# A change to a kernel

A Trainium2 kernel in raw Bass. Each change is traced through the code before it is run; then its result is given, and at the end why.

## The inputs

From the reference program:

~~~python
kernel_name = 'mk_seq_preln_d1_jaxref_r8_c5e590'
~~~

The reference program's inputs, by name, type and shape:

~~~text
L0_attn_x: float32 [8, 256, 256]
L0_attn_wq: float32 [256, 16, 128]
L0_attn_wk: float32 [256, 16, 128]
L0_attn_wv: float32 [256, 16, 128]
L0_attn_wo: float32 [16, 128, 256]
L0_ffn_gate_w: float32 [8, 256]
L0_ffn_w1: float32 [8, 256, 176]
L0_ffn_w3: float32 [8, 256, 176]
L0_ffn_w2: float32 [8, 176, 256]
L0_ffn_sw1: float32 [256, 352]
L0_ffn_sw3: float32 [256, 352]
L0_ffn_sw2: float32 [352, 256]
~~~

## The kernel

This version passes the check below. Parts that the changes do not touch are left out, as marked.

~~~python
from contextlib import ExitStack
import itertools
import numpy as np
import concourse.bass as bass
from concourse import mybir
F32 = mybir.dt.float32
F32R = mybir.dt.float32r
I32 = mybir.dt.int32
ALU = mybir.AluOpType
ACT = mybir.ActivationFunctionType
AX = mybir.AxisListType
P = 128
B, S, D = 8, 256, 256
N, H = 16, 128
DC = D // P
ST = S // P
G, GH = 4, 4
GW = GH * H
NT = B * ST
E, I = 8, 176
SI = 2 * I
UW = 2 * I
EPS = 1e-5
MASKED = -1e30
SCALE = float(H) ** -0.5
# ... lines 26 to 31 left out
GE = 3 * DC * GW
# ... lines 33 to 36 left out
TOP = 2
# ... lines 38 to 43 left out
NF = (TOP * SEQS * S - E * (P - 1) + P - 1) // P
# ... lines 45 to 49 left out
ESLOTS, NEAR = 12, 4
# ... lines 51 to 55 left out
def build(nc, x, wq, wk, wv, wo, gate_w, w1, w3, w2, sw1, sw3, sw2, cos_t, sin_t, mask_t, ident_t,
          order_t, base_t, own_t, route_t, plan_t, zero_t, out):
    ctx = ExitStack()
    with ctx:
        def sb(name, shape, dt=F32):
            return ctx.enter_context(nc.sbuf_tensor(name, shape, dt))
        def sem(name):
            return ctx.enter_context(nc.semaphore(name))
        resid = sb("resid", [P, NT, D])
        stage = sb("stage", [P, NSTAGE, CH])
        whl = [sb(f"w_{b}", [P, G * GE + N * D], F32R) for b in ("hi", "lo")]
        ident = sb("ident", [P, P])
        xn = sb("xn", [P, ST, D])
        xnt_all = [sb(f"xnt_{b}", [P, DC * S], F32R) for b in ("hi", "lo")]
        work = sb("work", [P, 2816])
        vbuf = [[sb(f"v_{b}{a}", [P, GW], F32R) for b in ("hi", "lo")] for a in range(2)]
        v_late = [sb(f"v_late{a}", [P, GW]) for a in range(2)]
# ... lines 73 to 95 left out
        pick = sb("pick", [P, TOP, ST * E])
        member = sb("member", [P, ST * E], F32R)
        prod = sb("prod", [P, 2, TOP, ST * E])
        red = sb("red", [P, 2, TOP, ST])
        slot = sb("slot", [P, TOP, ST], I32)
        own = sb("own", [P, ST])
# ... lines 102 to 110 stand in the diff
        def wos(b):
            return whl[b][:, G * GE:].rearrange("p (n d) -> p n d", n=N)
        xnt = [t[:, :].rearrange("p (c s) -> p c s", c=DC) for t in xnt_all]
        rope_cos = work[:, 0:1024].rearrange("p (a c s) -> p a c s", a=2, c=2)
        rope_sin = work[:, 1024:2048].rearrange("p (a c s) -> p a c s", a=2, c=2)
        roped = rope_cos
        prob = [work[:, 2048 + 384 * a:2432 + 384 * a] for a in range(2)]
        US = 2 * DC * UW
        ups_s = [whl[0][:, b * US:(b + 1) * US].rearrange("p (u c m) -> p u c m", u=2, c=DC) for b in range(2)]
        d0 = 2 * US
        DE = 4 * D
        downs_e = whl[0][:, d0:d0 + E * DE].rearrange("p (e k m) -> p e k m", e=E, k=2)
        UE = 2 * DC * UW
        ups_e = [whl[1][:, 0:E * UE].rearrange("p (e b c m) -> p b e c m", e=E, b=2, c=DC)[:, b] for b in range(2)]
        ends = (d0 + E * DE, E * UE)
        downs_s = [whl[b][:, ends[b]:ends[b] + SB * D].rearrange("p (n d) -> p n d", n=SB) for b in range(2)]
        assert max(ends) + SB * D <= G * GE
        back = [whl[1][:, t * TOP * D:(t + 1) * TOP * D].bitcast(F32) for t in range(NT)]
        assert NT * TOP * D <= E * UE
        above, later, sooner = (xn[:, :, :].rearrange("p t d -> p (t d)")[:, a * ST * E * E:(a + 1) * ST * E * E].rearrange(
            "p (t i j) -> p t i j", t=ST, i=E) for a in range(3))
        th = xn[:, 1, D // 2:D // 2 + NT]
        wtop = xn[:, 1, D // 2 + NT:D // 2 + 3 * NT].rearrange("p (c t) -> p c t", c=TOP)
        before, behind = (route[:, a * E * E:(a + 1) * E * E].rearrange("p (i j) -> p i j", i=E) for a in range(2))
# ... lines 135 to 143 left out
        act_s = [[t[:, 0:SB * P].rearrange("p (k m) -> p k m", k=SB) for t in two] for two in vbuf]
        acts_e = work[:, 2048:2048 + 4 * P].rearrange("p (a m) -> p a m", a=2)
        far = G * GE
        assert (ESLOTS - NEAR) * RW <= N * D
        x_slot = [stage_all[:, n * RW:(n + 1) * RW] for n in range(NEAR)]
        x_slot += [whl[1][:, far + n * RW:far + (n + 1) * RW].bitcast(F32) for n in range(ESLOTS - NEAR)]
# ... lines 150 to 160 left out
        plan_room = (xn[:, :, :].rearrange("p t d -> p (t d)"), work[:, 1024:1728])
        xs_d = nc.dram_tensor("rows_by_expert", (XROWS, RW), F32, kind="Internal").ap()
        res_d = nc.dram_tensor("results_by_token", (PAIRS + E * (S + P), D), F32, kind="Internal").ap()
        w_d = nc.dram_tensor("weights_split", (2, P, G * GE), F32, kind="Internal").ap()
        xt_d = nc.dram_tensor("rows_transposed", (B, P, ST * D), F32, kind="Internal").ap()
        bank = [ctx.enter_context(nc.psum_tensor(f"bank{a}", [P, 512], F32)) for a in range(8)]
        def cut(a, inner):
            return bank[a][:, :].rearrange("p (a b) -> p a b", b=inner)
        p_qk = [cut(0, S), cut(1, S)]
        p_v = bank[2]
# ... lines 171 to 175 left out
        p_gate = [bank[a][:, 0:ST * E].rearrange("p (t e) -> p t e", t=ST) for a in (4, 3, 7)]
        p_rank = [bank[a][:, 0:ST * E] for a in (3, 4, 7)]
        p_total = [bank[a][:, ST * E:ST * E + E] for a in (3, 4, 7)]
        def p_us(t, u):
            return bank[((0, 1), (2, 3), (4, 5))[t][u] if t < S1 else 1 - u]
        p_ue = [bank[0], bank[1]]
        p_as = [cut(2, P), cut(3, P)]
        p_yy = [bank[4], bank[5]]
# ... lines 184 to 198 left out
        kept = [sem(f"kept{a}") for a in range(2)]
        ups_in = sem("ups_in")
        downs_in = sem("downs_in")
        experts_in = sem("experts_in")
        stats_done = sem("stats_done")
        mv_done = sem("mv_done")
# ... lines 205 to 210 stand in the diff
        resid_done = sem("resid_done")
        v_ps = sem("v_ps")
        v_hi = sem("v_hi")
        v_lo = sem("v_lo")
        qk_ps = sem("qk_ps")
        rope_mul = sem("rope_mul")
# ... lines 217 to 284 left out
        came = [sem(f"came{a}") for a in range(NT)]
        fin_first = sem("fin_first")
        fin_done = sem("fin_done")
        fin_last = sem("fin_last")
        stored = sem("stored")
        pieces = []
# ... lines 291 to 297 stand in the diff
            for who in range(2):
# ... lines 299 to 344 stand in the diff
            pair = len(kept_at) % 2
            parts = [stage[:, RAW + 2 * pair + b, :].bitcast(F32R)[:, 0:width] for b in range(2)]
            add_piece(loads, [(lambda t: t[:, 0:width], parts[0], parts[1])])
            kept_at.append([(stage[0:r, RAW + 2 * pair + b, at:at + n], w_d[a, q:q + r, to:to + n])
                            for b, at, n, r, a, q, to in places])
        for u in range(2):
# ... lines 351 to 353 left out
        for n in range(0, SB, 2):
            loads, places = [], []
            for k in range(min(2, SB - n)):
                r = min(P, SI - (n + k) * P)
                loads.append((lambda t, r=r, k=k: t[0:r, k * D:(k + 1) * D], sw2[(n + k) * P:(n + k) * P + r, :]))
                places += [(b, k * D, D, r, b, 0, ends[b] + (n + k) * D) for b in range(2)]
            add_kept(loads, len(loads) * D, places)
        for e in range(E):
# ... lines 362 to 365 left out
            loads, places = [], []
            for k, r in ((0, P), (1, E_TAIL)):
                loads.append((lambda t, r=r, k=k: t[0:r, k * D:(k + 1) * D], w2[e][k * P:k * P + r, :]))
                places += [(b, k * D, D, r, 0, 0, d0 + e * DE + (2 * k + b) * D) for b in range(2)]
            places.append((0, D, D, E_TAIL, 0, 64, d0 + e * DE + 2 * D))
            add_kept(loads, 2 * D, places)
# ... lines 372 to 379 left out
        for n, (loads, _) in enumerate(pieces):
            total[slot_of(n)] += 16 * len(loads)
            staged_count.append(total[slot_of(n)])
        FIRST, LAST = 0, B - 1
        def split_schedule():
            heads = [(FIRST, h) for h in range(10) for _ in range(2)]
            heads += [(b, h) for b in range(1, LAST) for h in (0, 2, 4, 8, 10)]
            assert len(heads) == NP - EARLY
            plan = {}
            for n, where in enumerate(heads, EARLY):
                plan.setdefault(where, []).append(n)
# ... lines 391 to 397 left out
        def rope_sum(eng, h):
            a = h % 2
            eng.tensor_tensor(roped[:, a], rope_cos[:, a], rope_sin[:, a], ALU.add).then_inc(rope_add, 1)
        block = ctx.enter_context(nc.Block())
        @block.sync
        def _(sp):
            x_t = x.rearrange("b (t p) d -> p (b t) d", p=P)
            sp.dma_start(resid[:, 0:ST, :], x_t[:, 0:ST, :]).then_inc(x_in, 16)
            sp.dma_start(ident[:, :], ident_t).then_inc(ident_in, 16)
            def rows_in(t):
# ... lines 408 to 410 left out
                src = xt_d[t // ST][:, t % ST * D:(t % ST + 1) * D].rearrange("p (c s) -> p c s", c=DC)
                sp.dma_start(xs_slot[t % XSLOTS], src).then_inc(xs_in[t % XSLOTS], 16)
            cleared_parts = []
            def clear(k, half):
# ... lines 415 to 419 left out
                cleared_parts.append((k, half))
            def piece_in(n):
# ... lines 422 to 424 left out
                for view, src in pieces[n][0]:
                    sp.dma_start(view(stage[:, slot_of(n), :]), src).then_inc(staged[slot_of(n)], 16)
            for n in range(NATT):
                piece_in(n)
                if n == 2:
                    for dst, src in ((cosn, cos_t), (sinn, sin_t)):
                        sp.dma_start(dst[:, :], src).then_inc(tables_in, 16)
# ... lines 432 to 446 left out
            for lo, hi, part in ((E_TAIL, 64, 2), (E_TAIL, P, 3), (64 + E_TAIL, P, 2)):
                there = w_d[0, lo:hi, d0:d0 + E * DE].rearrange("p (e m) -> p e m", e=E)[:, :, part * D:(part + 1) * D]
                sp.dma_start(there, zero_t[0:(hi - lo) * E, 0:D].rearrange("(p e) d -> p e d", e=E)).then_inc(blank, 16)
            def keep(k):
                sp.wait_ge(w_lo[1], lo_count(NATT + k + 1, 1))
                for part, there in kept_at[k]:
                    sp.dma_start(there, part).then_inc(kept[k % 2], 16)
# ... lines 454 to 468 left out
            def free(g):
                sp.wait_ge(qk_ps, LAST * N + (g + 1) * GH)
                sp.wait_ge(v_ps, LAST * 2 * G + 2 * (g + 1))
            def part_in(a, lo, hi, done):
                sp.dma_start(whl[a][:, lo:hi].bitcast(F32), w_d[a, :, lo:hi]).then_inc(done, 16)
# ... lines 474 to 476 left out
            def tile_in(j):
# ... lines 478 to 481 left out
                at = first_tiles[0:1, 1, j:j + 1] if j < NF else late_tiles[0:1, 1, j - NF:j - NF + 1]
                row = nc.values_load(at, engines=(mybir.EngineType.SP,), min_val=0,
                                     max_val=XROWS - P, skip_runtime_bounds_check_because="a tile of the list")
                sp.dma_start(x_slot[j % ESLOTS], xs_d[bass.ds(row, P), :]).then_inc(x_got[j % ESLOTS], 16)
            for g in range(G):
# ... lines 487 to 491 left out
                if g == G - 1:
                    sp.wait_ge(rope_mul, B * N)
# ... lines 494 to 522 left out
            def result_in(t):
                src = res_d[t * TOP * P:(t + 1) * TOP * P, :].rearrange("(p c) d -> p (c d)", c=TOP)
                sp.dma_start(back[t], src).then_inc(came[t], 16)
# ... lines 526 to 543 left out
        def _(pe):
            def three(out, lhs, rhs, start, stop, more=False):
                for n, (a, b) in enumerate(((1, 0), (0, 0), (0, 1))):
                    mm = pe.matmul(out, lhs[a], rhs[b], start=start and n == 0, stop=stop and n == 2,
                                   skip_group_check=more)
                return mm
            def transpose_xn(b):
                pe.wait_ge(xn_done, b + 1)
                for c in range(DC):
                    for t in range(ST):
# ... lines 554 to 569 stand in the diff
            def scores(j):
                h, a = j % N, j % 2
                if j < WHOLE:
                    pe.wait_ge(rope_add, j + 1)
                else:
                    pe.wait_ge(qkt_lo, j + 1 - WHOLE)
                pe.matmul(p_s[a][:, 0, 0:P], roped[:, a, 0, 0:P], roped[:, a, 1, 0:P], start=True, stop=True)
                if j < WHOLE:
                    mm = pe.matmul(p_s[a][:, 1, :], roped[:, a, 0, P:2 * P], roped[:, a, 1, :], start=True, stop=True)
                else:
                    mm = three(p_s[a][:, 1, :], [qkt[a][b][:, 0, P:2 * P] for b in range(2)],
                               [qkt[a][b][:, 1, :] for b in range(2)], True, True)
                mm.then_inc(s_ps, 1)
            def transpose_probs(h):
                for k in range(3):
                    mm = pe.transpose(p_t[:, k, :], prob[h % 2][:, k * P:(k + 1) * P], ident[:, :])
                mm.then_inc(pt_ps, 1)
            def attend(h):
                g, cols = h // GH % 2, slice(h % GH * H, (h % GH + 1) * H)
                three(p_o[:, h % 2, :], [vbuf[g][b][:, cols] for b in range(2)],
# ... lines 590 to 592 left out
            def output(h):
                for t in range(ST):
                    mm = three(p_y[:, t, :], [att[h % 2][b][:, t * P:(t + 1) * P] for b in range(2)],
                               [wos(b)[:, h, :] for b in range(2)], h == 0 and t == 0,
                               h == N - 1 and t == ST - 1, more=True)
                mm.then_inc(y_ps, 1)
            def sequence(b):
                j0 = b * N
                soon = int(b is LAST)
                for h in range(12 if b is LAST else N):
                    pe.wait_ge(prob_done, j0 + h + 1)
                    transpose_probs(h)
                    if b is not LAST or h + 2 < N:
                        if b is not FIRST:
                            if h + soon == 6:
                                pe.wait_ge(xt2_cp, b)
                            if h + soon == 7:
                                pe.wait_ge(logit_done, b)
                            if h + soon == 12:
                                pe.wait_ge(place_done, 2 * b)
                        scores(j0 + h + 2)
# ... lines 614 to 621 stand in the diff
                        if b is LAST and unit < 2:
                            return
                        if h % 4 == 0:
# ... lines 625 to 632 stand in the diff
                        pe.wait_ge(rope_mul, j0 + 15)
                        transpose_xn(b + 1)
                    if b is not FIRST and h + soon in (4, 5):
                        pe.wait_ge(max_done[1], j0 + h + 3)
                        if h + soon == 4:
                            turn_rows(b, soon)
# ... lines 639 to 641 left out
                    if h % GH == 0:
                        pe.wait_ge(v_lo, b * 4 + h // GH + 1)
                        pe.wait_ge(v_hi, b * 8 + 2 * (h // GH) + 2)
                    attend(h)
                    if b is not FIRST and h + soon == 10:
                        pe.wait_ge(max_done[1], j0 + h + 3)
                        ranks(b, soon)
                    if h >= 1 or b is not FIRST:
                        pe.wait_ge(o_lo, j0 + h)
# ... lines 651 to 657 stand in the diff
                def probs(h):
                    pe.wait_ge(prob_done, j0 + h + 1)
                    transpose_probs(h)
                def attended(h):
                    pe.wait_ge(pt_lo, j0 + h + 1)
                    attend(h)
                def finished(h):
                    pe.wait_ge(o_lo, j0 + h + 1)
                    output(h)
# ... lines 667 to 669 left out
                pe.wait_ge(v_lo, B * G)
                pe.wait_ge(v_hi, B * 2 * G)
# ... lines 672 to 689 left out
            def turn_rows(n, a):
                pe.wait_ge(xn2_done, n)
                for t in range(ST):
                    for c in range(DC):
                        mm = pe.transpose(p_turn[a][:, t * DC + c, :], xn2[:, t, c * P:(c + 1) * P], ident[:, :])
                mm.then_inc(xt2_ps, 1)
            def gate_scores(n, a):
                pe.wait_ge(xt2_cp, n)
                for t in range(ST):
                    for c in range(DC):
                        mm = pe.matmul(p_gate[a][:, t, :], xt2[:, t * DC + c, :], gate_t[:, c, :], start=c == 0,
                                       stop=c == DC - 1)
                mm.then_inc(gate_ps, 1)
            def ranks(n, a):
                pe.wait_ge(routed, (n - 1) * RP + 4)
                pe.wait_ge(logit_done, n)
                first, second = member[:, 0:E], member[:, E:ST * E]
                pe.matmul(p_rank[a], order[:, 0, :], member[:, :], start=True, stop=False)
                pe.matmul(p_rank[a][:, E:ST * E], order[:, 1, :], first, start=False, stop=True)
                pe.matmul(p_total[a], order[:, 1, :], first, start=True, stop=False)
                pe.matmul(p_total[a], order[:, 1, :], second, start=False, stop=True).then_inc(rank_ps, 1)
            def up_s(t, u):
                if u == 0:
                    pe.wait_ge(xs_lo, t + 1)
                    if t == 0:
                        pe.wait_ge(rope_mul, B * N - 1)
                        pe.wait_ge(ups_in, 16)
                    elif t == 1:
                        pe.wait_ge(v_hi, B * 2 * G)
# ... lines 719 to 724 left out
                elif t == 0:
                    pe.wait_ge(rope_mul, B * N)
# ... lines 727 to 734 left out
                for c in range(DC):
                    mm = three(p_us(t, u)[:, 0:UW], [xs_t[b][:, t % 2, c, :] for b in range(2)],
                               [ups_s[b][:, u, c, :] for b in range(2)], c == 0, c == DC - 1)
                mm.then_inc(us_ps, 1)
            def turn_s(t):
# ... lines 740 to 744 left out
                for k in range(SB):
                    r = min(P, SI - k * P)
                    mm = pe.transpose(p_as[t % 2][0:r, k, :], acts_s[:, t % 2, k * P:k * P + r], ident[:, :])
                mm.then_inc(as_ps, 1)
            def down_s(t):
# ... lines 750 to 759 left out
                for k in range(SB):
                    r = min(P, SI - k * P)
                    mm = three(p_yy[t % 2][:, 0:D], [act_s[t % 2][b][0:r, k, :] for b in range(2)],
                               [downs_s[b][0:r, k, :] for b in range(2)], k == 0, k == SB - 1)
                mm.then_inc(ys_ps, 1)
            def turn_x(j):
# ... lines 766 to 768 left out
                for c in range(DC):
                    mm = pe.transpose(p_xe[:, c, :], x_slot[j % ESLOTS][:, c * P:(c + 1) * P], ident[:, :])
                mm.then_inc(xe_ps, 1)
            def up_e(j, e):
# ... lines 773 to 779 left out
                for c in range(DC):
                    mm = three(p_ue[j % 2][:, 0:UW], [xe_t[b][:, j % 2, c, :] for b in range(2)],
                               [ups_e[b][:, bass.ds(e, 1), c, :] for b in range(2)], c == 0, c == DC - 1)
                mm.then_inc(ue_ps, 1)
            def turn_e(j):
                pe.wait_ge(acts_e_done, j + 1)
                for k in range(2):
                    mm = pe.transpose(p_as[j % 2][:, k, :], acts_e[:, j % 2, k * P:(k + 1) * P], ident[:, :])
                mm.then_inc(ae_ps, 1)
# ... lines 789 to 801 left out
                pe.matmul(y, both, downs_e[0:64 + E_TAIL, bass.ds(e, 1), 1, 0:D], start=False, stop=False)
                pe.matmul(y, both, downs_e[0:64 + E_TAIL, bass.ds(e, 1), 1, D:2 * D], start=False, stop=True).then_inc(ye_ps, 1)
            def tile_expert(j):
                if j == NF:
                    pe.wait_ge(plan_done, 2)
                at = first_tiles[0:1, 0, j:j + 1] if j < NF else late_tiles[0:1, 0, j - NF:j - NF + 1]
# ... lines 808 to 817 stand in the diff
                values(0, c)
            for h in range(2):
                scores(h)
                pe.wait_ge(rope_mul, h + 1)
# ... lines 822 to 830 stand in the diff
            for b in range(1, B):
                sequence(b)
            closing()
            pe.wait_ge(first_plan_done, 2)
            e = {}
            for j in range(2):
# ... lines 837 to 840 left out
            pe.wait_ge(experts_in, 16 * (2 * G - 1))
# ... lines 842 to 880 left out
        def _(dve):
            def split_lo(n):
                _, seen = pieces[n]
                dve.wait_ge(w_hi, n + 1)
                for view, hi, lo in seen:
                    op = nc.vector.tensor_tensor(lo, view(stage[:, slot_of(n), :]), hi, ALU.subtract)
                op.then_inc(w_lo[0], 1)
# ... lines 888 to 892 left out
                dve.wait_ge(stats_done, b + 1)
                for t in range(ST):
                    op = nc.vector.bn_aggr(mv[:, t, :], stats[:, t, :])
                op.then_inc(mv_done, 1)
            def norm_x(b):
                dve.wait_ge(rstd_done, b + 1)
# ... lines 899 to 904 stand in the diff
                c = cosn[:, None, :].to_broadcast([P, 2, S])
                nc.vector.tensor_tensor(rope_cos[:, a], p_qk[a][:, :, :], c, ALU.mult)
            def rope_sines(h):
                a = h % 2
                for lo, hi in ((0, 64), (64, 0)):
                    sn = sinn[lo:lo + 64, None, :].to_broadcast([64, 2, S])
                    op = nc.vector.tensor_tensor(rope_sin[lo:lo + 64, a], p_qk[a][hi:hi + 64, :, :], sn,
                                                 ALU.mult)
                op.then_inc(rope_mul, 1)
# ... lines 914 to 921 left out
            def value_lo(g):
                v = vbuf[g % 2]
                nc.vector.tensor_tensor(v[1][:, :], p_v[:, :], v[0][:, :], ALU.subtract).then_inc(v_lo, 1)
            def probs_lo():
                nc.vector.tensor_tensor(pts[1][:, :, :], p_t[:, 0:2, :], pts[0][:, :, :],
                                        ALU.subtract).then_inc(pt_lo, 1)
            def att_lo(h):
                a = h % 2
                nc.vector.tensor_tensor(att[a][1][:, :], p_o[:, a, :], att[a][0][:, :],
                                        ALU.subtract).then_inc(o_lo, 1)
            def xnt_low(b):
                dve.wait_ge(xnt_hi, b + 1)
                nc.vector.tensor_tensor(xnt[1][:, :, :], p_qk[0][:, :, :], xnt[0][:, :, :],
                                        ALU.subtract).then_inc(xnt_lo, 1)
            def sequence(b):
                j0 = b * N
                soon = int(b is LAST)
                for h in range(12 if b is LAST else N):
# ... lines 940 to 952 left out
                    if h == 11 and b is LAST:
                        dve.wait_ge(rope_mul, B * N)
                        dve.wait_ge(rope_add, B * N - 1)
                        rope_sum(nc.vector, N - 1)
                    if h == 11 and b is not LAST:
                        xnt_low(b + 1)
                    if h % 4 == 1 and (b is not LAST or h < 12):
                        dve.wait_ge(v_hi, b * 8 + 3 + h // 2)
                        value_lo((h // GH + 1) % G)
                    dve.wait_ge(o_hi, j0 + h + 1)
                    att_lo(h)
                    if h == 0 and b is not FIRST:
                        residual(b - 1)
                    if b is not FIRST:
# ... lines 967 to 979 left out
                    if b is not LAST:
                        if h == 4:
                            if b is FIRST:
# ... lines 983 to 992 left out
                    for n in split_now(b, h):
                        if lo_by(n) == 0:
                            split_lo(n)
# ... lines 996 to 1045 left out
            def rows_norm(n, b):
                dve.wait_ge(rstd2_done, n)
                for t in range(ST):
                    op = nc.vector.tensor_scalar(xn2[:, t:t + 1, 0:D], resid[:, bass.ds(b * ST + t, 1), :], mv[:, t, 0:1],
                                                 rstd[:, t:t + 1], ALU.subtract, ALU.mult)
# ... lines 1051 to 1079 left out
            def rows_low(t):
                dve.wait_ge(xs_hi, t + 1)
                nc.vector.tensor_tensor(xs_t[1][:, t % 2], xs_slot[t % XSLOTS], xs_t[0][:, t % 2], ALU.subtract).then_inc(xs_lo, 1)
# ... lines 1083 to 1087 left out
            def low_s(t):
                dve.wait_ge(as_hi, t + 1)
                for lo, hi, r in ((0, SB - 1, P), (SB - 1, SB, S_TAIL)):
                    op = nc.vector.tensor_tensor(act_s[t % 2][1][0:r, lo:hi, :], p_as[t % 2][0:r, lo:hi, :],
                                                 act_s[t % 2][0][0:r, lo:hi, :], ALU.subtract)
# ... lines 1093 to 1098 left out
            def low_x(j):
                dve.wait_ge(xe_hi, j + 1)
                nc.vector.tensor_tensor(xe_t[1][:, j % 2], p_xe[:, 0:DC, :], xe_t[0][:, j % 2],
                                        ALU.subtract).then_inc(xe_lo, 1)
# ... lines 1103 to 1106 left out
            def low_e(j):
                dve.wait_ge(ae_hi, j + 1)
                a = j % 2
                nc.vector.tensor_tensor(act_e[1][:, a, 0, :], p_as[a][:, 0, :], act_e[0][:, a, 0, :], ALU.subtract)
                nc.vector.tensor_tensor(act_e[0][64:64 + E_TAIL, a, 1, :], p_as[a][0:E_TAIL, 1, :],
                                        act_e[0][0:E_TAIL, a, 1, :], ALU.subtract).then_inc(ae_lo, 1)
# ... lines 1113 to 1116 left out
            def plan_tiles(which, part):
                late = which == 1
                n = NL if late else NF
# ... lines 1120 to 1133 left out
                result = late_tiles if late else first_tiles
                done = plan_done if late else first_plan_done
                if part == 0:
                    if late:
                        dve.wait_ge(plan_in, 16)
                        dve.wait_ge(place_done, 2 * B)
                        step(nc.vector.tensor_tensor(count, base[:, :], first_row, ALU.subtract))
                    else:
# ... lines 1142 to 1144 left out
                        step(nc.vector.scalar_tensor_tensor(count, base[:, :], -float(P - 1), first_row, ALU.add, ALU.subtract))
                    step(nc.vector.tensor_tensor(over, count[:, :, None].to_broadcast([P, E, 16]),
                                                 steps[:, None, :].to_broadcast([P, E, 16]), ALU.is_gt))
                if part == 1:
                    step(nc.vector.tensor_reduce(tiles, over, AX.X, ALU.add))
                    if late:
                        nc.vector.tensor_tensor(skip, tiles, taken[:, 1:E + 1], ALU.subtract)
                        step(nc.vector.tensor_tensor(rest, tiles, taken[:, 0:E], ALU.subtract))
                if part == 2:
                    step(nc.vector.tensor_tensor(sums, (rest if late else tiles)[:, None, :].to_broadcast([P, E, E]), upto,
                                                 ALU.mult))
                    step(nc.vector.tensor_reduce(upto_n, sums, AX.X, ALU.add))
                    if not late:
                        step(nc.vector.tensor_scalar(most[:, 1:E + 1], upto_n, float(NF), 1.0, ALU.min, ALU.mult))
                        nc.vector.tensor_tensor(taken[:, 0:E], most[:, 1:E + 1], most[:, 0:E], ALU.subtract)
                if part == 3:
                    step(nc.vector.tensor_tensor(past, upto_n[:, None, :].to_broadcast([P, n, E]),
                                                 tile_n[:, :, None].to_broadcast([P, n, E]), ALU.is_le))
                if part == 4:
                    nc.vector.tensor_reduce(tile_x, past, AX.X, ALU.add)
                    step(nc.vector.tensor_tensor(held, past, (skip if late else tiles)[:, None, :].to_broadcast([P, n, E]),
                                                 ALU.mult))
                if part == 5:
                    step(nc.vector.tensor_reduce(tile_d, held, AX.X, ALU.add))
                    if late:
                        step(nc.vector.tensor_scalar(tile_d, tile_d, taken[:, 0:1], 1.0, ALU.subtract, ALU.mult))
                if part == 6:
                    nc.vector.tensor_scalar(result[:, 0, :], tile_x, float(E - 1), 1.0, ALU.min, ALU.mult).then_inc(done, 1)
                    step(nc.vector.scalar_tensor_tensor(tile_a, tile_d, -float(P), tile_r, ALU.mult, ALU.add))
                    nc.vector.scalar_tensor_tensor(result[:, 1, :], tile_x, float(REGION), tile_a, ALU.mult,
                                                   ALU.add).then_inc(done, 1)
# ... lines 1176 to 1179 left out
                dve.wait_ge(fin_last, 2 * (t - BY_POOL) + 1)
                nc.vector.scalar_tensor_tensor(resid[:, t, :], back[t][:, D:], wtop[:, 1, t:t + 1], resid[:, t, :],
                                               ALU.mult, ALU.add).then_inc(fin_last, 1)
            nc.vector.memset(mhalf[:, :], -0.5)
            dve.wait_ge(x_in, 16)
            norm_stats(0)
# ... lines 1186 to 1194 stand in the diff
                rope_sines(h)
            def early_max(h):
                dve.wait_ge(s_ps, h + 1)
# ... lines 1198 to 1205 stand in the diff
            dve.wait_ge(v_hi, 1)
            value_lo(0)
            dve.wait_ge(rope_add, 1)
            dve.wait_ge(qk_ps, 3)
            rope_cosines(2)
            dve.wait_ge(exp_done[1], 1)
# ... lines 1212 to 1216 left out
            sequence(FIRST)
# ... lines 1218 to 1276 left out
        def _(act):
            def split_hi(n):
                _, seen = pieces[n]
                if n == NATT:
                    wait_pieces(act, NATT)
                if n >= NATT + 2:
                    act.wait_ge(kept[n % 2], kept_count(n - NATT - 2))
                act.wait_ge(staged[slot_of(n)], staged_count[n])
# ... lines 1285 to 1293 stand in the diff
            def exps(j, h):
                a = h % 2
                for t, c in ((0, slice(0, P)), (1, slice(P, 3 * P))):
                    act.wait_ge(max_done[t], j + 1)
                    nc.scalar.activation(prob[a][:, c], prob[a][:, c], ACT.Exp, bias=bias[:, a, t:t + 1], scale=-1.0,
                                         accum_out=rsum[:, a, t:t + 1]).then_inc(exp_done[t], 1)
# ... lines 1300 to 1304 left out
            def xnt_high(b):
                act.wait_ge(xnt_ps, b + 1)
                nc.scalar.copy(xnt[0][:, :, :], p_qk[0][:, :, :]).then_inc(xnt_hi, 1)
            def sequence(b):
                j0 = b * N
                soon = int(b is LAST)
                for h in range(12 if b is LAST else N):
                    act.wait_ge(pt_ps, j0 + h + 1)
                    nc.scalar.copy(pt_late[:, :], p_t[:, 2, :])
                    nc.scalar.copy(pts[0][:, :, :], p_t[:, 0:2, :]).then_inc(pt_hi, 1)
# ... lines 1315 to 1322 left out
                    if h == 11 and b is not LAST:
                        xnt_high(b + 1)
                    if h % 2 == 1 and (b is not LAST or h < 12):
                        act.wait_ge(v_ps, b * 8 + 3 + h // 2)
                        values_hi((2 + h // 2) % 8)
                    act.wait_ge(o_ps, j0 + h + 1)
                    nc.scalar.copy(att[h % 2][0][:, :], p_o[:, h % 2, :]).then_inc(o_hi, 1)
                    if b is LAST and h == 11:
                        rows_high(0)
                    if b is not FIRST:
# ... lines 1333 to 1338 left out
                    if b is FIRST and h == 9:
                        act.wait_ge(order_in, 16)
                        nc.scalar.copy(order[:, :, :], xt2[:, 0:2, :]).then_inc(order_set, 1)
            def closing():
                j0 = LAST * N
                def probs_high(h):
                    act.wait_ge(pt_ps, j0 + h + 1)
                    nc.scalar.copy(pt_late[:, :], p_t[:, 2, :])
                    nc.scalar.copy(pts[0][:, :, :], p_t[:, 0:2, :]).then_inc(pt_hi, 1)
# ... lines 1348 to 1350 left out
                def attended(h):
                    act.wait_ge(o_ps, j0 + h + 1)
                    nc.scalar.copy(att[h % 2][0][:, :], p_o[:, h % 2, :]).then_inc(o_hi, 1)
# ... lines 1354 to 1372 left out
            def rows_turned(n, a):
                act.wait_ge(xt2_ps, n)
                nc.scalar.copy(xt2[:, :, :], p_turn[a][:, :, :]).then_inc(xt2_cp, 1)
            def logits(n, a):
                act.wait_ge(gate_ps, n)
                nc.scalar.copy(pair[:, 1, :], p_gate[a].rearrange("p t e -> p (t e)")).then_inc(logit_done, 1)
            def rows_high(t):
                act.wait_ge(xs_in[t % XSLOTS], 16 * (t // XSLOTS + 1))
                if t == 0:
                    act.wait_ge(qk_ps, B * N)
                    act.wait_ge(v_ps, B * 2 * G)
                if t >= 2:
                    act.wait_ge(us_ps, 2 * t - 2)
                nc.scalar.copy(xs_t[0][:, t % 2], xs_slot[t % XSLOTS]).then_inc(xs_hi, 1)
# ... lines 1387 to 1391 left out
            def high_s(t):
# ... lines 1393 to 1395 left out
                for lo, hi, r in ((0, SB - 1, P), (SB - 1, SB, S_TAIL)):
                    op = nc.scalar.copy(act_s[t % 2][0][0:r, lo:hi, :], p_as[t % 2][0:r, lo:hi, :])
                op.then_inc(as_hi, 1)
            def high_x(j):
                act.wait_ge(xe_ps, j + 1)
                nc.scalar.copy(xe_t[0][:, j % 2], p_xe[:, 0:DC, :]).then_inc(xe_hi, 1)
# ... lines 1402 to 1404 left out
            def high_e(j):
                act.wait_ge(ae_ps, j + 1)
                nc.scalar.copy(act_e[0][:, j % 2], p_as[j % 2][:, 0:2, :]).then_inc(ae_hi, 1)
            def result(j):
# ... lines 1409 to 1411 left out
                nc.scalar.copy(y_slot[j % YSLOTS], p_yy[j % 2][:, 0:D]).then_inc(ye_cp, 1)
            def copy_rows():
                act.wait_ge(xn2_done, B)
                nc.scalar.copy(twin[:, :, 0:D], xn2[:, :, 0:D]).then_inc(twin_done, 1)
            def scale(t):
                act.wait_ge(came[t], 16)
                if t >= XSLOTS:
                    act.wait_ge(fin_done, t - XSLOTS + 1)
                for c in range(TOP):
                    op = nc.scalar.activation(scaled[t % XSLOTS][:, c * D:(c + 1) * D], back[t][:, c * D:(c + 1) * D], ACT.Copy,
                                              scale=wtop[:, c, t:t + 1])
# ... lines 1423 to 1429 stand in the diff
            values_hi(0)
# ... lines 1431 to 1440 stand in the diff
            sequence(FIRST)
            for b in range(1, B):
                sequence(b)
            closing()
            high_x(0)
# ... lines 1446 to 1487 left out
        def _(pool):
# ... lines 1489 to 1493 left out
            def low(h):
                a = h % 2
                nc.gpsimd.tensor_tensor(qkt[a][1][:, :, :], roped[:, a], qkt[a][0][:, :, :],
                                        ALU.subtract).then_inc(qkt_lo, 1)
            def sequence(b):
                j0 = b * N
                soon = int(b is LAST)
                for h in range(13 if b is LAST else N):
                    if b is not LAST or h + 3 < N - 1:
# ... lines 1503 to 1508 stand in the diff
                        if h + soon == 10:
                            first_place(b)
                        if h + soon == 11:
                            weigh(b)
                        if h + soon == 12:
# ... lines 1514 to 1523 left out
                    if b is not FIRST:
# ... lines 1525 to 1555 left out
                    for n in split_now(b, h - 1):
                        if lo_by(n) == 1:
                            split_lo(n)
                for n in split_now(b, N - 1):
                    if lo_by(n) == 1:
                        split_lo(n)
            def split_lo(n):
                _, seen = pieces[n]
                pool.wait_ge(w_hi, n + 1)
                for view, hi, lo in seen:
                    op = nc.gpsimd.tensor_tensor(lo, view(stage[:, slot_of(n), :]), hi, ALU.subtract)
                op.then_inc(w_lo[1], 1)
# ... lines 1568 to 1576 left out
            def sooner_first(n):
# ... lines 1578 to 1581 left out
                nc.gpsimd.tensor_tensor(later, later, sooner, ALU.subtract).then_inc(routed, 1)
# ... lines 1583 to 1589 left out
            def address(n, b):
# ... lines 1591 to 1593 left out
                nc.gpsimd.tensor_tensor(gaps[:, bass.ds(b * ST, ST)], red[:, 1, 0, :], red[:, 1, 1, :],
                                        ALU.subtract).then_inc(routed, 1)
# ... lines 1596 to 1606 left out
                nc.gpsimd.indirect_dma_start(
                    out=xs_d, out_offset=bass.IndirectOffsetOnAxis(ap=slot[:, c, t:t + 1], axis=0),
                    in_=row, in_offset=None).then_inc(scattered, 16)
            def results_out(j, tiles):
                pool.wait_ge(ye_cp, tiles)
                nc.gpsimd.indirect_dma_start(
# ... lines 1613 to 1628 stand in the diff
            for b in range(1, B):
                sequence(b)
            pool.wait_ge(scattered, 64 * (B - 1))
            rsqrt(mv2_done, vare2_done, rstd2_done, B, ST)
            for c, rows in enumerate((xn2, twin)):
                op = nc.gpsimd.tensor_scalar(rows[:, :, D].bitcast(I32), own[:, :], float(c), 1.0, ALU.add, ALU.mult)
# ... lines 1635 to 1665 left out
def shape_constants():
    fraction = (np.float32(2.0) * np.arange(H // 2, dtype=np.float32)) / np.float32(H)
# ... lines 1668 to 1672 left out
    def every(row):
        return np.broadcast_to(np.asarray(row, np.float32), (P, len(row))).copy()
# ... lines 1675 to 1691 left out
def kernel(**inputs):
# ... lines 1693 to 1696 left out
    for name, a in [(n, inputs[n]) for n in _INS] + list(shape_constants().items()):
        a = np.ascontiguousarray(a)
        arrays[f"in_{name}"] = a
        args.append(nc.dram_tensor(f"in_{name}", a.shape, mybir.dt.from_np(a.dtype), kind="ExternalInput").ap())
    args.append(nc.dram_tensor("out_x", (B, S, D), F32, kind="ExternalOutput").ap())
# ... lines 1702 to 1704 left out
~~~

## The check

Each version is built for the chip and then run in the instruction-level simulator with its race detector on. The run must end, and the outputs must be finite and agree with the reference within bounds. A version can fail by a data race, a semaphore race, a deadlock, NaN or inf, wrong values, a read of memory that it has not written, or a refusal by the build. The simulator fills memory that was never written with NaN and refuses most reads of bytes that still belong to an earlier tile.

## Change 1, to the kernel above

~~~diff
--- before.py
+++ after.py
@@ -102,9 +102,11 @@
         gaps = sb("gaps", [P, NT])
         tally = sb("tally", [P, 2, E + 1])
         most, taken = tally[:, 0, :], tally[:, 1, :]
-        def wqk(m, b, g):
-            at = g * GE + m * DC * GW
-            return whl[b][:, at:at + DC * GW].rearrange("p (c n h) -> p c n h", c=DC, n=GH)
+        def wqk_pair(b, g, c, a):
+            at = g * GE + (2 * c + a) * GW
+            return whl[b][:, at:at + GW]
+        def wqk(m, b, g, c, n):
+            return wqk_pair(b, g, c, n // 2)[:, (2 * m + n % 2) * H:(2 * m + n % 2 + 1) * H]
         def wvs(b, g):
             at = g * GE + 2 * DC * GW
             return whl[b][:, at:at + DC * GW].rearrange("p (c m) -> p c m", c=DC)
@@ -205,6 +207,10 @@
         vare_done = sem("vare_done")
         rstd_done = sem("rstd_done")
         xn_done = sem("xn_done")
+        first_xn = sem("first_xn")
+        first_ps = sem("first_ps")
+        first_hi = sem("first_hi")
+        first_lo = sem("first_lo")
         xnt_ps = sem("xnt_ps")
         xnt_hi = sem("xnt_hi")
         xnt_lo = sem("xnt_lo")
@@ -291,7 +297,7 @@
         def lo_by(n):
             if n >= NATT:
                 return 1
-            return int(n not in (0, 2, 3, 4))
+            return int(n not in (0, 2, 3, 5))
         def lo_count(n, who):
             return sum(lo_by(m) == who for m in range(n))
         def wait_pieces(eng, n):
@@ -299,46 +305,40 @@
                 wait(eng, w_lo[who], lo_count(n, who))
         def add_piece(loads, seen):
             pieces.append((loads, seen))
-        def add_first_group():
-            def pair_of(n, c):
-                loads, seen = [], []
-                for m, w in enumerate((wq, wk)):
-                    part = lambda t, m=m: t[:, m * 2 * H:(m + 1) * 2 * H]
-                    loads.append((part, w[c * P:(c + 1) * P, n:n + 2, :].rearrange("p n h -> p (n h)")))
-                    dst = [wqk(m, b, 0)[:, c, n:n + 2].rearrange("p n (two j) -> p n two j", two=2) for b in range(2)]
-                    seen.append((lambda t, m=m: t[:, m * 2 * H:(m + 1) * 2 * H].rearrange("p (n j two) -> p n two j", two=2,
-                                                                                          j=H // 2), dst[0], dst[1]))
-                add_piece(loads, seen)
+        def add_pair(g, a):
             for c in range(DC):
-                pair_of(0, c)
-            for c in range(DC):
-                add_piece([(lambda t: t, wv[c * P:(c + 1) * P, 0:GH, :].rearrange("p n h -> p (n h)"))],
-                          [(lambda t: t, wvs(0, 0)[:, c], wvs(1, 0)[:, c])])
-            for c in range(DC):
-                pair_of(2, c)
-        def add_group(g):
-            for m, w in enumerate((wq, wk)):
-                for c in range(DC):
-                    src = w[c * P:(c + 1) * P, g * GH:(g + 1) * GH, :].rearrange("p n h -> p (n h)")
-                    dst = [wqk(m, b, g)[:, c].rearrange("p n (two j) -> p n two j", two=2) for b in range(2)]
-                    add_piece([(lambda t: t, src)],
-                              [(lambda t: t.rearrange("p (n j two) -> p n two j", two=2, j=H // 2), dst[0], dst[1])])
+                n = g * GH + 2 * a
+                loads = [(lambda t, m=m: t[:, m * 2 * H:(m + 1) * 2 * H],
+                          w[c * P:(c + 1) * P, n:n + 2, :].rearrange("p n h -> p (n h)")) for m, w in enumerate((wq, wk))]
+                dst = [wqk_pair(b, g, c, a).rearrange("p (a two j) -> p a two j", two=2, j=H // 2) for b in range(2)]
+                add_piece(loads, [(lambda t: t.rearrange("p (a j two) -> p a two j", two=2, j=H // 2), dst[0], dst[1])])
+        def add_values(g):
             for c in range(DC):
                 src = wv[c * P:(c + 1) * P, g * GH:(g + 1) * GH, :].rearrange("p n h -> p (n h)")
                 add_piece([(lambda t: t, src)], [(lambda t: t, wvs(0, g)[:, c], wvs(1, g)[:, c])])
-        def add_output(g):
-            for n in range(g * GH, (g + 1) * GH, 2):
-                src = wo[n:n + 2].rearrange("n h d -> h n d")
-                add_piece([(lambda t: t.rearrange("p (n d) -> p n d", n=2), src)],
-                          [(lambda t: t.rearrange("p (n d) -> p n d", n=2), wos(0)[:, n:n + 2], wos(1)[:, n:n + 2])])
-        add_first_group()
-        add_group(1)
-        add_output(0)
-        add_group(2)
-        add_output(1)
-        add_group(3)
-        add_output(2)
-        add_output(3)
+        def add_output(n):
+            src = wo[n:n + 2].rearrange("n h d -> h n d")
+            add_piece([(lambda t: t.rearrange("p (n d) -> p n d", n=2), src)],
+                      [(lambda t: t.rearrange("p (n d) -> p n d", n=2), wos(0)[:, n:n + 2], wos(1)[:, n:n + 2])])
+        add_pair(0, 0)
+        add_values(0)
+        add_pair(0, 1)
+        for g in range(1, G):
+            add_pair(g, 0)
+            add_values(g)
+            add_output((g - 1) * GH)
+            add_pair(g, 1)
+            add_output((g - 1) * GH + 2)
+        add_output(N - GH)
+        add_output(N - 2)
+        def pieces_for(what, h):
+            at = 3 * DC + 4 * DC * (h // GH)
+            if what == "output":
+                late = h // GH == G - 1
+                return at + (1 if late else 5) if h % GH < 2 else at + (2 if late else 8)
+            if what == "values":
+                return at + 3 + h % GH
+            return at + (2 if h % GH < 2 else 7)
         NATT = len(pieces)
         kept_at = []
         def add_kept(loads, width, places):
@@ -554,16 +554,19 @@
                         mm = pe.transpose(p_qk[0][:, c, t * P:(t + 1) * P],
                                           xn[:, t, c * P:(c + 1) * P], ident[:, :])
                 mm.then_inc(xnt_ps, 1)
-            def project(h):
+            def project(h, first=False):
                 for m in range(2):
                     for c in range(DC):
-                        w = [wqk(m, b, h // GH)[:, c, h % GH] for b in range(2)]
+                        if first and m == 0:
+                            pe.wait_ge((first_lo, xnt_lo)[c], 1)
+                            wait_pieces(pe, c + 1)
+                        w = [wqk(m, b, h // GH, c, h % GH) for b in range(2)]
                         mm = three(p_qk[h % 2][:, m, :], w, [xnt[b][:, c] for b in range(2)],
                                    c == 0, c == DC - 1)
                 mm.then_inc(qk_ps, 1)
-            def values(unit, c):
+            def values(unit, c, into=p_v):
                 g, t = unit // 2, unit % 2
-                mm = three(p_v[:, :], [xnt[b][:, c, t * P:(t + 1) * P] for b in range(2)],
+                mm = three(into[:, :], [xnt[b][:, c, t * P:(t + 1) * P] for b in range(2)],
                            [wvs(b, g)[:, c] for b in range(2)], c == 0, c == DC - 1)
                 if c == DC - 1:
                     mm.then_inc(v_ps, 1)
@@ -614,8 +617,8 @@
                     if b is not LAST or h + 4 < N:
                         if h == 12:
                             pe.wait_ge(xnt_lo, b + 2)
-                        if b is FIRST and h in (0, 4, 8):
-                            wait_pieces(pe, (10, 18, 26)[h // 4])
+                        if b is FIRST and h in (0, 2, 4, 6, 8, 10):
+                            wait_pieces(pe, pieces_for("heads", h))
                         project((h + 4) % N)
                     unit = (2 + h // 2) % (2 * G)
                     def half_values():
@@ -625,8 +628,10 @@
                             pe.wait_ge(v_hi, b * 8 + 2 + h // 2)
                         if h % 4 == 2:
                             pe.wait_ge(v_lo, b * 4 + 2 + h // 4)
+                        if b is FIRST and h == 0:
+                            pe.wait_ge(v_lo, 1)
                         if b is FIRST and h in (0, 1, 4, 5, 8, 9):
-                            wait_pieces(pe, (11, 19, 27)[h // 4] + h % 4)
+                            wait_pieces(pe, pieces_for("values", h))
                         values(unit, h % 2)
                     half_values()
                     if h == 11 and b is not LAST:
@@ -651,7 +656,7 @@
                         if h == 1:
                             wait(pe, resid_done, b)
                         if b is FIRST and h % 2 == 1:
-                            wait_pieces(pe, (13, 21, 29, 31)[h // 4] + h % 4 // 2)
+                            wait_pieces(pe, pieces_for("output", h - 1))
                         output((h - 1) % N)
             def closing():
                 j0 = LAST * N
@@ -808,10 +813,13 @@
                 return nc.values_load(at, engines=(mybir.EngineType.PE,), min_val=0,
                                       max_val=E - 1, skip_runtime_bounds_check_because="an expert of the list")
             pe.wait_ge(ident_in, 16)
-            transpose_xn(0)
-            pe.wait_ge(xnt_lo, 1)
-            wait_pieces(pe, 2)
-            project(0)
+            pe.wait_ge(first_xn, 1)
+            for c in range(DC):
+                pe.transpose(p_qk[0][:, c, 0:P], xn[:, 0, c * P:(c + 1) * P], ident[:, :])
+            pe.wait_ge(xn_done, 1)
+            for c, done in enumerate((first_ps, xnt_ps)):
+                pe.transpose(p_qk[0][:, c, P:2 * P], xn[:, 1, c * P:(c + 1) * P], ident[:, :]).then_inc(done, 1)
+            project(0, first=True)
             project(1)
             wait_pieces(pe, 4)
             for c in range(DC):
@@ -822,9 +830,8 @@
                 wait_pieces(pe, 6)
                 project(h + 2)
                 if h == 0:
-                    pe.wait_ge(v_lo, 1)
                     for c in range(DC):
-                        values(1, c)
+                        values(1, c, bank[7])
             sequence(FIRST)
             pe.wait_ge(route_in, 64)
             pe.wait_ge(order_set, 1)
@@ -899,6 +906,8 @@
                 for t in range(ST):
                     op = nc.vector.tensor_scalar(xn[:, t, :], resid[:, b * ST + t, :], mv[:, t, 0:1],
                                                  rstd[:, t:t + 1], ALU.subtract, ALU.mult)
+                    if b is FIRST and t == 0:
+                        op.then_inc(first_xn, 1)
                 op.then_inc(xn_done, 1)
             def rope_cosines(h):
                 a = h % 2
@@ -1186,9 +1195,11 @@
             norm_mv(0)
             norm_x(0)
             split_lo(0)
-            xnt_low(0)
-            for n in (2, 3, 4):
-                split_lo(n)
+            for c, (ready, done) in enumerate(((first_hi, first_lo), (xnt_hi, xnt_lo))):
+                dve.wait_ge(ready, 1)
+                nc.vector.tensor_tensor(xnt[1][:, c, :], p_qk[0][:, c, :], xnt[0][:, c, :], ALU.subtract).then_inc(done, 1)
+            split_lo(2)
+            split_lo(3)
             def rope(h):
                 dve.wait_ge(qk_ps, h + 1)
                 rope_cosines(h)
@@ -1198,8 +1209,7 @@
                 mask_and_max(h)
             dve.wait_ge(tables_in, 32)
             rope(0)
-            dve.wait_ge(rope_mul, 1)
-            rope_sum(nc.vector, 0)
+            split_lo(5)
             rope(1)
             dve.wait_ge(mask_in, 16)
             early_max(0)
@@ -1285,9 +1295,9 @@
                 for view, hi, lo in seen:
                     op = nc.scalar.copy(hi, view(stage[:, slot_of(n), :]))
                 op.then_inc(w_hi, 1)
-            def values_hi(unit):
+            def values_hi(unit, out=p_v):
                 dst = (vbuf[unit // 2 % 2][0], v_late[unit // 2 % 2])[unit % 2]
-                nc.scalar.copy(dst[:, :], p_v[:, :]).then_inc(v_hi, 1)
+                nc.scalar.copy(dst[:, :], out[:, :]).then_inc(v_hi, 1)
             def qkt_high(h):
                 a = h % 2
                 nc.scalar.copy(qkt[a][0][:, :, :], roped[:, a]).then_inc(qkt_hi, 1)
@@ -1423,7 +1433,9 @@
                 op.then_inc(scaled_done, 1)
             for n in range(2):
                 split_hi(n)
-            xnt_high(0)
+            for c, (ready, done) in enumerate(((first_ps, first_hi), (xnt_ps, xnt_hi))):
+                act.wait_ge(ready, 1)
+                nc.scalar.copy(xnt[0][:, c, :], p_qk[0][:, c, :]).then_inc(done, 1)
             for n in range(2, 8):
                 split_hi(n)
             act.wait_ge(v_ps, 1)
@@ -1431,10 +1443,10 @@
             split_hi(8)
             split_hi(9)
             exps(0, 0)
-            act.wait_ge(v_ps, 2)
-            values_hi(1)
             act.wait_ge(inv_done, 1)
             normalise(0)
+            act.wait_ge(v_ps, 2)
+            values_hi(1, bank[7])
             split_hi(10)
             split_hi(11)
             exps(1, 1)
@@ -1503,6 +1515,9 @@
                         pool.wait_ge(rope_mul, j0 + h + 4)
                         pool.wait_ge(s_ps, j0 + h + 2)
                         rope_sum(nc.gpsimd, (h + 3) % N)
+                    if b is FIRST and h == 0:
+                        split_lo(10)
+                        split_lo(11)
                     if b is not FIRST:
                         if h + soon == 9:
                             choose(b)
@@ -1613,16 +1628,19 @@
                     out=res_d, out_offset=bass.IndirectOffsetOnAxis(ap=x_slot[j % ESLOTS][:, D:RW].bitcast(I32), axis=0),
                     in_=y_slot[j % YSLOTS], in_offset=None).then_inc(y_out[j % YSLOTS], 16)
             rsqrt(mv_done, vare_done, rstd_done, 1, ST)
-            for n in (1, 5, 6, 7, 8):
-                split_lo(n)
+            split_lo(1)
+            split_lo(4)
+            pool.wait_ge(rope_mul, 1)
+            rope_sum(nc.gpsimd, 0)
+            split_lo(6)
             pool.wait_ge(rope_mul, 2)
             rope_sum(nc.gpsimd, 1)
-            split_lo(9)
-            split_lo(10)
+            split_lo(7)
+            split_lo(8)
             pool.wait_ge(rope_mul, 3)
             pool.wait_ge(s_ps, 1)
             rope_sum(nc.gpsimd, 2)
-            split_lo(11)
+            split_lo(9)
             sequence(FIRST)
             pool.wait_ge(route_in, 64)
             pool.wait_ge(own_in, 16)
~~~

### Trace

**Step 1. Hunks in order.**
- Layout: `wqk` becomes `wqk_pair` plus `wqk`. It cuts the first 4·GW of each `GE` in `whl`.
- Four new semaphores: `first_xn`, `first_ps`, `first_hi`, `first_lo`.
- `lo_by`: DVE now takes 0, 2, 3, 5, and Pool takes 1, 4 and 6 onward.
- Pieces are reordered, and `pieces_for` gives the counts.
- `project(first=True)` waits per c; `values` takes a destination bank.
- PE sequence: new counts, and `v_lo >= 1` at h = 0.
- PE prologue: split transposes in bank 0, `values(1)` into `bank[7]`, and the prologue wait on `v_lo` removed.
- DVE: `first_xn` increment, halved `xnt` low copies, `rope_sum(0)` dropped, `split_lo(5)` after `rope(0)`.
- ACT: halved `xnt` high copies; `values_hi(1, bank[7])` moved after `normalise(0)`.
- Pool: takes `rope_sum(0)`, and the splits are reordered.

**Step 2. Does the new weight layout agree with its readers?** GW = 512 and GE = 3072. Blocks `2*c + a` are 0..3, offsets 0..2047, and `wvs` starts at 2048. In one block the stage holds (m, n, h), that is four runs of 128. `"p (a j two) -> p a two j"` gives a = 2m + n, and the reader takes `(2 * m + n % 2) * H`. Head 6 (g = 1, n = 2) reads pair 1, first column of each m. The layouts match.

**Step 3. Counts.** Group 0 has pieces 0,1 (heads), 2,3 (values), 4,5 (heads). Group 1 has 6,7 heads, 8,9 values, 10 output, 11,12 heads, 13 output. Each later group takes eight, to 29, then 30 and 31. NATT = 32, as before (6 + 18 + 8).
- heads: h = 0 gives 8, covering 6,7. h = 2 gives 13, covering 11,12. h = 10 gives 22 + 7 = 29, covering 27,28.
- values: h = 0 gives 9, h = 1 gives 10, h = 9 gives 26, covering 25.
- output: `pieces_for("output", 0)` is 11, covering piece 10. Argument 2 gives 14, 12 gives 31 and 14 gives 32.

All counts cover what is read.

**Step 4. Can the prologue stall?** ACT splits 0 and 1, then waits on `first_ps`, which needs only `xn` and `ident`. DVE does `split_lo(0)`, then both low halves, 2 and 3. Pool does 1 and 4. `project(0)` needs pieces 1 and 2, hence splits 0 and 1, both available. `rope(0)` raises `rope_mul` to 1, Pool sums, and `scores(0)` gets `rope_add` 1. `project(2)` waits for six pieces: 5 is split by DVE after `rope(0)`, 4 by Pool before its `rope_mul` wait. At Pool h = 0, `rope_sum(3)` waits for `rope_mul` 4 and `s_ps` 2, both reached before PE needs piece 10. No cycle appears in the printed lines. The slot waits inside `piece_in` are left out.

**Step 5. Rope sum moved to Pool.** `roped[:, 0]` is summed after `rope_mul >= 1`. DVE overwrites it in `rope_cosines(2)` after `rope_add >= 1` and `qk_ps >= 3`. PE reaches the third `qk_ps` only after issuing `scores(0)`, and the Trainium skill's TensorE page says matmuls complete in program order. All `rope_add` increments here now come from Pool, in order. Both data and counts are covered.

**Step 6. Bank 7 for value unit 1.** PE writes it and raises `v_ps` to 2; ACT reads after `act.wait_ge(v_ps, 2)`. Unit 0 in `p_v` is still read by DVE's `value_lo(0)`, and the next writer of `p_v`, unit 2 at h = 0, waits for `v_hi` 2 and the added `v_lo` 1. The same `v_hi` wait puts ACT's bank 7 read ahead of later PE work. Which attention tiles share bank 7 is in left-out lines.

**Step 7. Are the split halves of bank 0 ordered?** `cut(0, S)` views one bank of 512 fp32: c = 0 is columns 0..255 and c = 1 is 256..511. PE runs
`pe.transpose(p_qk[0][:, c, P:2 * P], ...).then_inc(done, 1)` for c = 0 with `first_ps`, and then c = 1 with no wait between. ACT may start `nc.scalar.copy(xnt[0][:, 0, :], p_qk[0][:, 0, :])` at `first_ps` = 1, while PE writes columns 384..511 of the same bank. The bytes are disjoint, the bank and all four quadrants are shared, and nothing orders the pair.

**Step 8. The next pair in that bank.** After `first_hi`, DVE reads c = 0 while ACT, after `xnt_ps`, copies c = 1: two engines in bank 0. Then DVE's first subtraction raises `first_lo` to 1. PE passes `pe.wait_ge((first_lo, xnt_lo)[c], 1)` for c = 0 and `wait_pieces(pe, 1)`, already met because DVE ran `split_lo(0)` earlier. It issues three matmuls into `p_qk[0][:, 0, :]`, columns 0..255. DVE's next instruction, once `xnt_hi` is in, reads `p_qk[0][:, 1, :]`, columns 256..511. PE's wait on `xnt_lo` comes only after the c = 0 matmuls. So PE writes bank 0 while DVE, or ACT for its second half, may be reading it.

**Step 9. Does disjointness close it?** The Trainium skill's PSUM page says a TensorE write and a VectorE or ScalarE read in one bank and quadrant collide even on disjoint columns, and tells authors to guard by bank. The removed `transpose_xn(0)`, whole-bank `xnt_high(0)` and `xnt_low(0)`, and `pe.wait_ge(xnt_lo, 1)` before `project(0)` kept the three engines apart. No remaining wait replaces them. The `start` of the c = 0 matmul clears only written bits, so the c = 1 values themselves survive; the trouble is the bank, not the numbers.

**Step 10. Other additions.** `first_xn` is raised by the t = 0 `tensor_scalar`, and PE reads only `xn[:, 0]` until `xn_done`. The four semaphores each have one increment and a wait for 1, so no wait is ambiguous. Operands keep legal types and engines.

**Step 11. Weighing.** The layout, counts, queue order and sums hold. What remains is bank 0 in the prologue: PE's c = 1 transpose against ACT's c = 0 copy is met first, then PE's first projection against the c = 1 readers. No semaphore orders either on any schedule. The forecast is a PSUM bank conflict reported as a data race. The doubt is whether the detector judges by bank or by bytes; judged by bytes alone, the version would pass.

Verdict before the run: it fails with a data race (chance of passing: 30 in 100).

### Result

The version failed with a data race.

~~~text
PsumBankConflict: PSUM bank conflict (core 0): Activation READ(bank0) and the earlier PE WRITE(bank0) both use PSUM bank 0, partitions 0-31, and nothing orders them: the earlier instruction is PE instruction #4 and engine Activation is only synchronized with PE instructions through #3.
Prior Instruction I-869 :  PE Matmult out=[dt.float32@bank0_set+384:[[512, 128], [1, 128]]] in=[dt.float32@ident_set:[[128, 128], [1, 128]], dt.float32@xn_set+384:[[512, 128], [1, 128]]] start_tensor_calc=True stop_tensor_calc=True is_transpose=True tile_size=(128, 128) tile_position=(0, 0)  update:S[xnt_ps]++1
Current Instruction I-11947 : ACT TensorCopy wait:S[first_ps]>=1 out=[dt.float32r@xnt_hi_set:[[512, 128], [1, 256]]] in=[dt.float32@bank0_set:[[512, 128], [1, 256]]]  update:S[first_hi]++1
~~~

## Trying a fix

Step 7 found this fault: PE instruction #4 is the `c = 1` transpose at `bank0_set+384`, while ACT's copy waits only for `first_ps`, raised by #3. Steps 8 and 9 name the same slip for DVE's reads and `project(0, first=True)`. Each half needs its own bank, which keeps the overlap.

~~~diff
--- before.py
+++ after.py
@@ -816,8 +816,8 @@
             pe.wait_ge(first_xn, 1)
             for c in range(DC):
-                pe.transpose(p_qk[0][:, c, 0:P], xn[:, 0, c * P:(c + 1) * P], ident[:, :])
+                pe.transpose(p_qk[c][:, 0, 0:P], xn[:, 0, c * P:(c + 1) * P], ident[:, :])
             pe.wait_ge(xn_done, 1)
             for c, done in enumerate((first_ps, xnt_ps)):
-                pe.transpose(p_qk[0][:, c, P:2 * P], xn[:, 1, c * P:(c + 1) * P], ident[:, :]).then_inc(done, 1)
+                pe.transpose(p_qk[c][:, 0, P:2 * P], xn[:, 1, c * P:(c + 1) * P], ident[:, :]).then_inc(done, 1)
             project(0, first=True)
             project(1)
@@ -1198,5 +1198,5 @@
             for c, (ready, done) in enumerate(((first_hi, first_lo), (xnt_hi, xnt_lo))):
                 dve.wait_ge(ready, 1)
-                nc.vector.tensor_tensor(xnt[1][:, c, :], p_qk[0][:, c, :], xnt[0][:, c, :], ALU.subtract).then_inc(done, 1)
+                nc.vector.tensor_tensor(xnt[1][:, c, :], p_qk[c][:, 0, :], xnt[0][:, c, :], ALU.subtract).then_inc(done, 1)
             split_lo(2)
             split_lo(3)
@@ -1436,5 +1436,5 @@
             for c, (ready, done) in enumerate(((first_ps, first_hi), (xnt_ps, xnt_hi))):
                 act.wait_ge(ready, 1)
-                nc.scalar.copy(xnt[0][:, c, :], p_qk[0][:, c, :]).then_inc(done, 1)
+                nc.scalar.copy(xnt[0][:, c, :], p_qk[c][:, 0, :]).then_inc(done, 1)
             for n in range(2, 8):
                 split_hi(n)
~~~

Half 0 stays in bank 0 and half 1 moves to bank 1. PE's last bank 0 transpose raises `first_ps`, and its first projection there waits for `first_lo`, after both readers. Bank 1 is next written by `project(1)`, behind the wait on `xnt_lo`. No count or space changes. The remaining risk is a fault hidden so far: the sharer of `bank[7]` and the stage slot waits stand in left-out lines. A pass is more likely than not. Chance of passing: 77 in 100.

The patched version passed the check.

The run confirms that one bank per half removes the reported conflict, and that no fault hidden behind it shows in the simulator; the patched version was not run on a chip. The patch cures the fault: the four changed lines keep the per-half hand-over and add no wait, so the split projection and the new weight layout both stay. Bank 1 is used earlier than before. The forecast's two risks, in `bank[7]` and the stage slots, did not show. The printed code shows no other place to mend.

## Why change 1 failed

The message names two engines in PSUM bank 0, partitions 0-31, that nothing orders, and the Trainium skill's page on PSUM states the rule behind it: two engines in one bank and quadrant at once collide even on disjoint columns. That page measured error 1004 and wrong read data on trn2, so a run on a chip is exposed to both whenever the accesses overlap in time.

Before the change, `transpose_xn(0)` raised `xnt_ps` once after all four transposes, and PE waited for `xnt_lo` before `project(0)`.

The trace in hindsight. Step 7 decided it, and it holds. Recounted: 32 pieces, head counts 8, 13 and 29, value counts 9, 10 and 26, output counts 11, 14, 31 and 32. Step 4 misnumbers what `project(0)` needs: counted from 0, as in step 3, it needs pieces 0 and 1, and its waits are for the counts 1 and 2. Its finding of no cycle does not change.

The result settles step 11's doubt: for two engines' accesses in PSUM, the detector judges by bank and partitions, not bytes. Step 8's further pairs (DVE against ACT, and `project(0)` against the c = 1 readers) were not reported. The patched version has neither, since the halves sit in different banks. Step 4 on stage slots and step 6 on other users of bank 7 rested on left-out lines. The patched version leaves both as the change made them and passes in the simulator.

To carry over. When one wait on a whole PSUM tile is split into per-half semaphores, check every pair of accesses by two engines that no wait orders any more: the producer's remaining writes, its next writes and the readers of both halves. Such a pair must not share bank and quadrant. Separate banks or separate quadrants do that, and a wait between the two accesses also makes them safe.
